# A change to a kernel

A Trainium2 kernel in raw Bass. Each change is traced through the code before it is run; then its result is given, and at the end why.

## The inputs

From the reference program:

~~~python
kernel_name = 'mk_xattn_ffn_d2_seqx_r2_1a0476'
~~~

The reference program's inputs, by name, type and shape:

~~~text
x: float32 [8, 100, 512]
ctx_768: float32 [8, 722, 384]
mask_BxS_bf1: bool [8, 100]
mask_BxS2_bf1: bool [8, 722]
mask_BxS2_bk0: bool [8, 722]
L0_xattn_Wq: float32 [512, 128]
L0_xattn_Wk: float32 [384, 128]
L0_xattn_Wv: float32 [384, 512]
L0_xattn_W_film_in: float32 [512, 1024]
L0_xattn_b_film_in: float32 [1024]
L0_xattn_W_film_out: float32 [512, 1024]
L0_xattn_b_film_out: float32 [1024]
L0_xattn_g_norm_in: float32 [512]
L0_xattn_b_norm_in: float32 [512]
L0_xattn_g_norm_out: float32 [512]
L0_xattn_b_norm_out: float32 [512]
L0_xattn_g_ffn: float32 [512]
L0_xattn_b_ffn: float32 [512]
L0_xattn_W1: float32 [512, 2048]
L0_xattn_b1: float32 [2048]
L0_xattn_W2: float32 [2048, 512]
L0_xattn_b2: float32 [512]
L0_xattn_log_dt: float32 [512]
L0_xattn_A_re: float32 [512, 64]
L0_xattn_A_im: float32 [512, 64]
L0_xattn_C_re: float32 [512, 64]
L0_xattn_C_im: float32 [512, 64]
L0_xattn_D_skip: float32 [512]
L0_xattn_mod_gate: float32 []
L0_ffn_gate_w: float32 [8, 512]
L0_ffn_gate_b: float32 [8]
L0_ffn_w1: float32 [8, 512, 2048]
L0_ffn_b1: float32 [8, 2048]
L0_ffn_w2: float32 [8, 2048, 512]
L0_ffn_b2: float32 [8, 512]
L1_xattn_ln_x_g: float32 [384]
L1_xattn_ln_x_b: float32 [384]
L1_xattn_ln_l_g: float32 [512]
L1_xattn_ln_l_b: float32 [512]
L1_xattn_qn_g: float32 [64]
L1_xattn_kn_g: float32 [64]
L1_xattn_Wq: float32 [512, 512]
L1_xattn_Wkv: float32 [1024, 384]
L1_xattn_Wlkv: float32 [1024, 512]
L1_xattn_Wo: float32 [512, 512]
L1_xattn_bo: float32 [512]
L1_ffn_Wg: float32 [512, 8]
L1_ffn_W1: float32 [8, 512, 2048]
L1_ffn_b1: float32 [8, 2048]
L1_ffn_W2: float32 [8, 2048, 512]
L1_ffn_b2: float32 [8, 512]
~~~

## The kernel

This version passes the check below. Parts that the changes do not touch are left out, as marked.

~~~python
from contextlib import ExitStack
import numpy as np
import concourse.bass as bass
from concourse import mybir
F32 = mybir.dt.float32
I32 = mybir.dt.int32
U8 = mybir.dt.uint8
ACT = mybir.ActivationFunctionType
ALU = mybir.AluOpType
AX = mybir.AxisListType
B, T, D = 8, 100, 512
NTOK = B * T
JCTX = J = 722
DC = 384
KD, KJ, KC = D // 128, (J + 127) // 128, DC // 128
JTAIL = J - 128 * (KJ - 1)
H0, DH0, TOPK = 4, 32, 32
H1, DH1 = 8, 64
# ... lines 19 to 24 stand in the diff
LA = T // LB
FLOOR = -1.0e30
GONE = -3.0e38
ROUND = 12582912.0
class Steps:
    def __init__(self, sem, names, ahead=0):
        self.sem, self.names, self.ahead = sem, list(names), ahead
        self.value = {n: k + 1 for k, n in enumerate(self.names)}
        assert len(self.value) == len(self.names)
        self.next = 0
    def __call__(self, name, rnd=0):
        return self.sem, (rnd + self.ahead) * len(self.names) + self.value[name]
    def done(self, name):
        assert self.names[self.next % len(self.names)] == name, (name, self.names[self.next % len(self.names)])
        self.next += 1
        return self.sem, 1
# ... lines 41 to 59 left out
def norm_vector(dve, pre, V, A, src, dst, st, mv, rs, gain=None, shift=None):
    for b in range(B):
        dve.bn_stats(st[:, b, :], src[:, b, :]).then_inc(*V.done(f"{pre}stats{b}"))
    for b in range(B):
        dve.wait_ge(*V(f"{pre}stats{b}"))
        dve.bn_aggr(mv[:, b, :], st[:, b, :]).then_inc(*V.done(f"{pre}mean{b}"))
    dve.wait_ge(*A(f"{pre}std"))
    dve.reciprocal(rs[:, 1, :], rs[:, 0, :]).then_inc(*V.done(f"{pre}rstd"))
    dve.wait_ge(*V(f"{pre}rstd"))
    for b in range(B):
        dve.tensor_scalar(dst[:, b, :], src[:, b, :], mv[:, b, 0:1], rs[:, 1, b:b + 1],
                          ALU.subtract, ALU.mult).then_inc(*V.done(f"{pre}centred{b}"))
    if gain is not None:
        for b in range(B):
            dve.wait_ge(*V(f"{pre}centred{b}"))
            dve.tensor_tensor(dst[:, b, :], dst[:, b, :], gain, ALU.mult).then_inc(*V.done(f"{pre}scaled{b}"))
        for b in range(B):
            dve.wait_ge(*V(f"{pre}scaled{b}"))
            dve.tensor_tensor(dst[:, b, :], dst[:, b, :], shift, ALU.add).then_inc(*V.done(f"{pre}shifted{b}"))
def norm_scalar(act, pre, V, A, mv, rs, eps):
    act.wait_ge(*V(f"{pre}mean{B - 1}"))
    act.activation(rs[:, 0, :], mv[:, :, 1], ACT.Sqrt, bias=eps[0:T, 0:1]).then_inc(*A.done(f"{pre}std"))
def turn_names():
    return [f"turned{b}" for b in range(B)]
# ... lines 84 to 91 left out
def turn_scalar(act, P, A, ps, dst):
    for b in range(B):
        act.wait_ge(*P(f"turned{b}"))
        act.activation(dst[:, :, b * T:(b + 1) * T], ps[:, b % 2, 0:KD * T].rearrange("p (k t) -> p k t", k=KD),
                       ACT.Copy).then_inc(*A.done(f"turned{b}"))
class Core:
    def __init__(self, nc, ctx, stage):
        self.nc, self.ctx, self.stage = nc, ctx, stage
    def sb(self, name, shape, dt=F32):
        return self.ctx.enter_context(self.nc.sbuf_tensor(f"{self.stage}_{name}", shape, dt))
    def ps(self, name, shape, dt=F32):
        return self.ctx.enter_context(self.nc.psum_tensor(f"{self.stage}_{name}", shape, dt))
    def sem(self, name):
        return self.ctx.enter_context(self.nc.semaphore(f"{self.stage}_{name}"))
    def block(self):
        return self.ctx.enter_context(self.nc.Block())
def stage_s4d_kernel(nc, I, G):
    with ExitStack() as ctx:
        c = Core(nc, ctx, "kern")
        ND = D // 128
        logdt, dt = c.sb("logdt", [128, ND]), c.sb("dt", [128, ND])
        Are, Aim, Cre, Cim = (c.sb(n, [128, ND, NS]) for n in ("Are", "Aim", "Cre", "Cim"))
        R, TH, EX = (c.sb(n, [128, ND, NS]) for n in ("R", "TH", "EX"))
# ... lines 115 to 123 left out
        PT = c.sb("PT", [128, LB, 128])
# ... lines 125 to 135 left out
        P0 = Steps(c.sem("pool_consts"), GN)
# ... lines 137 to 140 left out
        V = Steps(c.sem("vector"), VN)
        A = Steps(c.sem("scalar"), ["dt", "ex", "sin", "cos"])
# ... lines 143 to 148 left out
        VL = Steps(c.sem("powers"), LN, ahead=1)
        NQ = (LA + 3) // 4
        PL = Steps(c.sem("table_turn"), [f"q{i}" for i in range(NQ)] + ["p", "k"], ahead=1)
        AL = Steps(c.sem("table_copy"), [f"q{i}" for i in range(NQ)] + ["p", "k"], ahead=1)
        PF = Steps(c.sem("transform"), ["f"])
        VF = Steps(c.sem("response"), ["kr", "ki"])
        block = c.block()
        @block.sync
        def _(sp):
            sp.dma_start(G.X[:], I["x"].rearrange("b t d -> t b d")).then_inc(s_in, 16)
# ... lines 159 to 161 left out
            sp.dma_start(G.ident[:], I["ident"]).then_inc(s_in, 16)
# ... lines 163 to 183 left out
        def _(act):
# ... lines 185 to 187 left out
            act.activation(EX[:], R[:], ACT.Exp).then_inc(*A.done("ex"))
# ... lines 189 to 192 left out
            act.sem_inc(AL.sem, len(AL.names))
            act.wait_ge(*P0("qt0"))
            with act.Fori(0, ND) as t:
                for i in range(NQ):
                    n = min(4, LA - 4 * i)
                    act.wait_ge(*PL(f"q{i}", t))
                    act.activation(QT[:, :, :, 4 * i:4 * i + n].rearrange("p g e a -> p a e g"),
                                   pq[:, i % 3, 0:n * 128].rearrange("p (a e g) -> p a e g", a=n, e=4),
                                   ACT.Copy).then_inc(*AL.done(f"q{i}"))
                act.wait_ge(*PL("p", t))
                act.activation(PT[:], pq[:, 3, :].rearrange("p (a d) -> p a d", a=LB),
                               ACT.Copy).then_inc(*AL.done("p"))
                act.wait_ge(*PL("k", t))
                act.activation(KK[:, bass.ds(t, 1), :, :, :].rearrange("p o g e b -> p (o g e b)"), pk[:],
                               ACT.Copy).then_inc(*AL.done("k"))
        @block.vector
        def _(dve):
            tt, ts, stt = dve.tensor_tensor, dve.tensor_scalar, dve.scalar_tensor_tensor
# ... lines 211 to 260 left out
            dve.tensor_reduce(farf[:], far8[:], AX.XY, ALU.max).then_inc(*V.done("far"))
# ... lines 262 to 265 left out
                def step(ins, name):
                    ins.then_inc(*VL.done(name))
                    dve.wait_ge(*VL(name, t))
# ... lines 269 to 318 left out
        def _(pe):
            pe.sem_inc(PL.sem, len(PL.names))
            pe.wait_ge(s_in, 32)
            with pe.Fori(0, ND) as t:
# ... lines 323 to 336 left out
                pt = PT[:].rearrange("p b (e g) -> p e b g", e=4)
# ... lines 338 to 349 left out
def stage_topk_attention(nc, I, G):
    with ExitStack() as ctx:
# ... lines 352 to 357 left out
        S, R = c.sb("S", [T, H0, J]), c.sb("R", [T, H0, J])
# ... lines 359 to 365 left out
        pt = c.ps("pt", [128, 2, 512])
# ... lines 367 to 371 left out
        V = Steps(c.sem("norm"), norm_vec_names("", False) + ["tmf", "tmq"])
        P = Steps(c.sem("x_turned"), turn_names() + ["q0", "q1"])
        A = Steps(c.sem("x_copied"), ["std"] + turn_names() + ["q0", "q1"])
# ... lines 375 to 527 left out
def stage_film_conv(nc, I, G):
    with ExitStack() as ctx:
# ... lines 530 to 545 left out
        py = c.ps("py", [128, 2, 512])
        s_w, s_k = c.sem("weights_in"), c.sem("consts_in")
        V = Steps(c.sem("vector"), norm_vec_names("", True)
# ... lines 549 to 551 left out
        A = Steps(c.sem("scalar"), ["std"] + [f"c{i}" for i in range(8)])
        P = Steps(c.sem("tensor"), [f"c{i}" for i in range(8)] + [f"f{b}" for b in range(B)]
                  + [f"{n}{b}" for b in range(B) for n in ("d", "o", "i")])
        GP = Steps(c.sem("pool"), [f"r{b}" for b in range(B)])
# ... lines 556 to 569 left out
        def _(pool):
            pool.wait_ge(*V("b4"))
            for b in range(B):
                pool.tensor_tensor(G.Y[:, b, :], G.N[:, b, :], bf[:, 3, :], ALU.add).then_inc(*GP.done(f"r{b}"))
        @block.vector
        def _(dve):
            tt, ts, stt = dve.tensor_tensor, dve.tensor_scalar, dve.scalar_tensor_tensor
            dve.wait_ge(s_k, 160)
            norm_vector(dve, "", V, A, G.N, X1, st, mv, rs, gain[:], shift[:])
            ts(bf[:, 0, :], bf[:, 0, :], mg[:, 0:1], 1.0, ALU.mult, ALU.add).then_inc(*V.done("b0"))
            ts(bf[:, 1, :], bf[:, 1, :], mg[:, 0:1], None, ALU.mult).then_inc(*V.done("b1"))
            ts(bf[:, 2, :], bf[:, 2, :], mg[:, 0:1], 1.0, ALU.mult, ALU.add).then_inc(*V.done("b2"))
            ts(bf[:, 3, :], bf[:, 3, :], mg[:, 0:1], None, ALU.mult).then_inc(*V.done("b3"))
# ... lines 583 to 595 left out
            for b in range(B):
# ... lines 597 to 602 left out
                dve.wait_ge(*GP(f"r{b}"))
# ... lines 604 to 608 left out
                tt(U[:, 1, :], py[0:T, b % 2, :], U[:, 0, :], ALU.mult).then_inc(*V.done(f"ox{b}"))
# ... lines 610 to 612 left out
                tt(G.Y[:, b, :], G.Y[:, b, :], U[:, 1, :], ALU.add).then_inc(*V.done(f"oz{b}"))
        @block.scalar
        def _(act):
            norm_scalar(act, "", V, A, mv, rs, G.eps)
            for i in range(8):
                act.wait_ge(*P(f"c{i}"))
                act.activation(cT[:, i // 2, (i % 2) * 400:(i % 2 + 1) * 400], pc[:, i % 2, 0:400],
                               ACT.Copy).then_inc(*A.done(f"c{i}"))
# ... lines 621 to 656 left out
def stage_mlp(nc, I, G):
    with ExitStack() as ctx:
# ... lines 659 to 661 left out
        b1 = c.sb("b1", [128, KF])
        W1, W2 = c.sb("W1", [128, KD, FF]), c.sb("W2", [128, KF, D])
        HT = c.sb("HT", [128, KF, NTOK])
        pt = c.ps("pt", [128, 2, 512])
        ph = c.ps("ph", [128, 4, 512])
        py = c.ps("py", [128, 2, 512])
        s_w1, s_w2, s_k = c.sem("w1_in"), c.sem("w2_in"), c.sem("consts_in")
        NH = 2 * KF
        V = Steps(c.sem("vector"), norm_vec_names("f", True) + [f"{n}{b}" for b in range(B) for n in ("y", "z")]
                  + norm_vec_names("o", True) + [f"x{b}" for b in range(B)])
        A = Steps(c.sem("scalar"), ["fstd"] + turn_names() + [f"h{i}" for i in range(NH)] + ["ostd"])
        P = Steps(c.sem("tensor"), turn_names() + [f"h{i}" for i in range(NH)] + [f"y{b}" for b in range(B)])
        block = c.block()
        @block.sync
        def _(sp):
            for i, n in enumerate(("g_ffn", "b_ffn", "g_out", "b_out", "b2")):
                sp.dma_start(rows[:, i, :], row_bcast(I[n], T)).then_inc(s_k, 16)
            sp.dma_start(b1[:], I["b1"]).then_inc(s_k, 16)
            sp.dma_start(W1[:], I["W1"].rearrange("(k p) n -> p k n", p=128)).then_inc(s_w1, 16)
            sp.dma_start(W2[:], I["W2"].rearrange("(k p) n -> p k n", p=128)).then_inc(s_w2, 16)
        @block.vector
        def _(dve):
            dve.wait_ge(s_k, 96)
            norm_vector(dve, "f", V, A, G.Y, G.N, st, mv, rs, rows[:, 0, :], rows[:, 1, :])
            for b in range(B):
                dve.wait_ge(*P(f"y{b}"))
                dve.tensor_tensor(G.Y[:, b, :], py[0:T, b % 2, :], G.Y[:, b, :], ALU.add).then_inc(*V.done(f"y{b}"))
                dve.wait_ge(*V(f"y{b}"))
                dve.tensor_tensor(G.Y[:, b, :], G.Y[:, b, :], rows[:, 4, :], ALU.add).then_inc(*V.done(f"z{b}"))
            dve.wait_ge(*V(f"z{B - 1}"))
            norm_vector(dve, "o", V, A, G.Y, G.N, st, mv, rs, rows[:, 2, :], rows[:, 3, :])
            for b in range(B):
                dve.wait_ge(*V(f"oshifted{b}"))
                dve.tensor_tensor(G.X[:, b, :], G.X[:, b, :], G.N[:, b, :], ALU.add).then_inc(*V.done(f"x{b}"))
        @block.scalar
        def _(act):
            norm_scalar(act, "f", V, A, mv, rs, G.eps)
            turn_scalar(act, P, A, pt, G.XT)
            for i in range(NH):
                act.wait_ge(*P(f"h{i}"))
                act.activation(HT[:, i // 2, (i % 2) * 400:(i % 2 + 1) * 400], ph[:, i % 4, 0:400], ACT.Gelu,
                               bias=b1[:, i // 2:i // 2 + 1]).then_inc(*A.done(f"h{i}"))
            norm_scalar(act, "o", V, A, mv, rs, G.eps)
        @block.tensor
        def _(pe):
            turn_tensor(pe, P, A, lambda b: V(f"fshifted{b}"), G.N, pt, G.ident)
            pe.wait_ge(*A(f"turned{B - 1}"))
            pe.wait_ge(s_w1, 16)
            for i in range(NH):
# ... lines 711 to 713 left out
                for k in range(KD):
                    ins = pe.matmul(ph[:, i % 4, 0:400], W1[:, k, f * 128:(f + 1) * 128],
# ... lines 716 to 718 left out
            pe.wait_ge(s_w2, 16)
            for b in range(B):
                if b >= 2:
                    pe.wait_ge(*V(f"y{b - 2}"))
                for f in range(KF):
# ... lines 724 to 730 stand in the diff
        Wg = c.sb("Wg", [128, KD, E])
        bgr = c.sb("bgr", [T, E])
        iom8 = c.sb("iom8", [T, E])
        tri, ones = c.sb("tri", [T, T]), c.sb("ones", [T, T])
        trash = c.sb("trash", [T, 2, B])
        L, EX, Q1, Q2 = (c.sb(n, [T, B, E]) for n in ("L", "EX", "Q1", "Q2"))
        oh = c.sb("oh", [T, 2, B, E])
        pre = c.sb("pre", [T, 2, B + 1, E])
        mx, idx = c.sb("mx", [T, 2, B]), c.sb("idx", [T, 2, B])
        pos, kp, fs, fg = (c.sb(n, [T, 2, B]) for n in ("pos", "kp", "fs", "fg"))
        sm, t1, t2 = (c.sb(n, [T, B]) for n in ("sm", "t1", "t2"))
        put = c.sb("put", [T, 2, B], I32)
# ... lines 743 to 748 stand in the diff
            if n:
                names += ["hide", "mx1"]
            names += [f"{x}{n}" for x in ("eq", "c", "idx", "oh")]
        for n in range(top):
            names += [f"pre{n}_{b}" for b in range(B + 1)]
        names += ["all"] if top == 2 else []
        for n in range(top):
            names += [f"{x}{n}" for x in ("cum", "pos", "pos1", "keep", "base", "slot", "tr", "trk", "tra", "put",
# ... lines 757 to 765 stand in the diff
        def _(sp):
            sp.dma_start(Wg[:], wg.rearrange("(k p) e -> p k e", p=128)).then_inc(s_k, 16)
            sp.dma_start(bgr[:], row_bcast(bg, T)).then_inc(s_k, 16)
            sp.dma_start(iom8[:], row_bcast(I["iota_m8"], T)).then_inc(s_k, 16)
# ... lines 770 to 775 stand in the diff
                pool.wait_ge(*V(f"put{n}"))
                for b in range(B):
                    pool.indirect_dma_start(xe[:, :], bass.IndirectOffsetOnAxis(ap=put[:, n, b:b + 1], axis=0),
                                            G.N[:, b, :], None).then_inc(s_out, 16)
            pool.wait_ge(s_out, 16 * top * B)
        @block.vector
        def _(dve):
            tt, ts, stt = dve.tensor_tensor, dve.tensor_scalar, dve.scalar_tensor_tensor
            def step(ins, name):
                ins.then_inc(*V.done(name))
                dve.wait_ge(*V(name))
            norm_vector(dve, "", V, A, G.X, G.N, st, mv, rs)
            dve.wait_ge(s_k, 96)
            dve.wait_ge(*P("logits"))
            step(tt(L[:], pl[:, 0:B * E].rearrange("p (b e) -> p b e", e=E), over_b(bgr[:]), ALU.add), "logit")
            step(dve.tensor_reduce(mx[:, 0], L[:], AX.X, ALU.max), "mx0")
# ... lines 792 to 812 left out
            for n in range(top):
                dve.wait_ge(*P(f"cum{n}"))
# ... lines 815 to 819 left out
                step(tt(fs[:, n], fg[:, n], pos[:, n], ALU.add), f"slot{n}")
# ... lines 821 to 826 left out
                step(dve.tensor_copy(G.slot[:, n], fg[:, n]), f"get{n}")
            step(dve.reciprocal(G.wt[:, 0], sm[:]), "g0")
            if top == 2:
# ... lines 830 to 832 left out
                step(tt(t1[:], G.wt[:, 0], G.wt[:, 1], ALU.add), "dsum")
                step(ts(t1[:], t1[:], 1e-9, None, ALU.add), "den")
                step(dve.reciprocal(t1[:], t1[:]), "rden")
                step(tt(G.wt[:, 0], G.wt[:, 0], t1[:], ALU.mult), "w0")
# ... lines 837 to 842 stand in the diff
            turn_scalar(act, P, A, pt, G.XT)
            act.wait_ge(*V("sub"))
            act.activation(EX[:], EX[:], ACT.Exp).then_inc(*A.done("exp"))
            if top == 2:
# ... lines 847 to 849 left out
        def _(pe):
            turn_tensor(pe, P, A, lambda b: V(f"centred{b}"), G.N, pt, G.ident)
            pe.wait_ge(s_k, 96)
            pe.wait_ge(*A(f"turned{B - 1}"))
            for b in range(B):
                for k in range(KD):
                    ins = pe.matmul(pl[:, b * E:(b + 1) * E], G.XT[:, k, b * T:(b + 1) * T], Wg[:, k, :],
                                    start=k == 0, stop=k == KD - 1)
            ins.then_inc(*P.done("logits"))
            for n in range(top):
                pe.wait_ge(*V("all" if top == 2 else f"pre{n}_{B}"))
                flat = lambda a: a.rearrange("p b e -> p (b e)")
# ... lines 862 to 874 stand in the diff
        XE = c.sb("XE", [R, NT, D])
# ... lines 876 to 922 stand in the diff
                                             ALU.mult, ALU.add).then_inc(*VG.done(f"x{n}_{b}"))
        @block.scalar
# ... lines 925 to 979 stand in the diff
                    if n:
                        pool.wait_ge(*VG(f"x{n - 1}_{b}"))
                    pool.indirect_dma_start(got[:, b, :], None, ye[:, :],
                                            bass.IndirectOffsetOnAxis(ap=G.slot[:, n, b:b + 1], axis=0)).then_inc(s_g, 16)
def stage_latents(nc, I, G):
    with ExitStack() as ctx:
        c = Core(nc, ctx, "lat")
        st, mv, rs = c.sb("st", [T, B, 6]), c.sb("mv", [T, B, 2]), c.sb("rs", [T, 2, B])
        rows = c.sb("rows", [T, 2, D])
        Wq, Wl = c.sb("Wq", [128, KD, D]), c.sb("Wl", [128, KD, 2 * D])
        gam = c.sb("gam", [128, 3])
        SQ = c.sb("SQ", [T, 2, D])
        QK = c.sb("QK", [T, 2, D])
        ss = c.sb("ss", [T, 2, 3, H1])
        pt = c.ps("pt", [128, 2, 512])
        pq = c.ps("pq", [128, 3, 512])
        s_w, s_k = c.sem("weights_in"), c.sem("consts_in")
        V = Steps(c.sem("vector"), norm_vec_names("x", False) + norm_vec_names("l", True) + ["gg", "gs"]
                  + [f"{n}{i}_{b}" for b in range(B) for i in range(2) for n in ("ss", "fl", "rn", "n")])
        A = Steps(c.sem("scalar"), ["xstd", "lstd"] + turn_names()
                  + [f"{n}_{b}" for b in range(B) for n in ("sq0", "sq1", "nm0", "nm1", "v", "t0", "t1")])
        P = Steps(c.sem("tensor"), turn_names() + [f"{n}_{b}" for b in range(B) for n in ("q", "k", "v", "t0", "t1")])
# ... lines 1002 to 1036 left out
        def _(act):
# ... lines 1038 to 1041 left out
            for b in range(B):
# ... lines 1043 to 1051 left out
                act.activation(G.VL[:, b, :], pq[0:T, 2, :], ACT.Copy).then_inc(*A.done(f"v_{b}"))
# ... lines 1053 to 1081 left out
def stage_attention(nc, I, G, name, J0, near):
    J = JCTX - J0
    KJ = (J + 127) // 128
    JTAIL = J - 128 * (KJ - 1)
    JA = J + T
    NP = (JA + 511) // 512
    PJ, HJ = J // NP, JA // NP
    with ExitStack() as ctx:
# ... lines 1090 to 1106 left out
        S, Pr = (G.N[:].rearrange("p b d -> p (b d)")[:, o:o + 2 * JA].rearrange("p (i j) -> p i j", i=2)
                 for o in (0, 2048))
        PT = c.sb("PT", [128, 2, KJ + 1, T])
# ... lines 1110 to 1120 left out
        whole = KJ if JTAIL == 128 else KJ - 1
        tiles = [(j * 128, 128) for j in range(KJ - 1)] + [((KJ - 1) * 128, JTAIL), (J, T)]
# ... lines 1123 to 1127 left out
        V0 = Steps(c.sem("vector_start"), ["tail", "lm"])
# ... lines 1129 to 1132 left out
        P = Steps(c.sem("tensor"), order + ["ot", "y"], ahead=1)
        A = Steps(c.sem("scalar"), ["q", "std"] + [f"x{k}{g}" for k, g in turns] + [f"v{j}" for j in range(KJ)]
                  + [f"{n}{p}" for p in range(KD) for n in ("sq", "nm")]
                  + [f"{n}{h}" for h in heads for n in (("e", "ta", "tb", "tc") if whole < KJ else ("e", "ta", "tc"))] + ["ot"], ahead=1)
        V = Steps(c.sem("vector"), [f"st{j}" for j in range(KJ)] + [f"mv{j}" for j in range(KJ)] + ["rs"]
# ... lines 1138 to 1140 left out
        GP = Steps(c.sem("pool"), ["kl", "vl"], ahead=1)
        block = c.block()
        @block.sync
        def _(sp):
# ... lines 1145 to 1150 left out
            with mine(sp):
                with sp.Fori(0, B) as b:
                    sp.wait_ge(*V(f"c{KJ - 1}", b - 1))
                    rows = I["ctx"][bass.ds(b, 1), J0:JCTX, :].rearrange("o j c -> (o j) c")
                    sp.dma_start(CR[:, 0:whole, :], rows[0:128 * whole, :].rearrange("(k p) c -> p k c", p=128)).then_inc(s_cr, 16)
# ... lines 1156 to 1158 left out
                    sp.sem_inc(s_here, 1)
                    sp.dma_start(mask8[:], I["kmask"][bass.ds(b, 1), J0:JCTX].to_broadcast((T, J))).then_inc(s_m, 16)
        @block.gpsimd
        def _(pool):
            with mine(pool):
                pool.sem_inc(GP.sem, 2)
                with pool.Fori(0, B) as b:
                    pool.wait_ge(*P(f"s{H1 - 1}", b - 1))
                    pool.tensor_copy(KT[:, :, J:JA], G.KL[:, :, bass.ds(b * T, T)]).then_inc(*GP.done("kl"))
                    pool.wait_ge(*P(f"o{H1 - 1}", b - 1))
                    pool.tensor_copy(Vv[0:T, KJ, :], G.VL[:, bass.ds(b, 1), :].rearrange("p o d -> p (o d)")).then_inc(*GP.done("vl"))
        @block.vector
        def _(dve):
            dve.memset(CR[64:128, KJ - 1, :], 0.0).then_inc(*V0.done("tail"))
            dve.memset(maskf[:, J:JA], 0.0).then_inc(*V0.done("lm"))
            with mine(dve):
                dve.sem_inc(V.sem, len(V.names))
                with dve.Fori(0, B) as b:
# ... lines 1177 to 1179 left out
                    for j in range(KJ):
                        dve.wait_ge(*V(f"st{j}", b))
                        dve.sem_inc(s_here, 1)
# ... lines 1183 to 1203 left out
                    for h in heads:
# ... lines 1205 to 1207 left out
                        dve.sem_inc(s_here, 1)
# ... lines 1209 to 1224 left out
        def _(act):
            with mine(act):
                act.sem_inc(A.sem, len(A.names))
                act.wait_ge(s_w, 80)
                with act.Fori(0, B) as b:
                    act.wait_ge(*P(f"s{H1 - 1}", b - 1))
                    act.activation(QTb[:], G.QL[:, :, bass.ds(b * T, T)], ACT.Copy).then_inc(*A.done("q"))
                    act.wait_ge(*V(f"mv{KJ - 1}", b))
                    act.activation(rs[:, 0, :], mv[:, :, 1], ACT.Sqrt, bias=G.eps[:, 0:1]).then_inc(*A.done("std"))
                    for n, (k, g) in enumerate(turns):
# ... lines 1235 to 1238 left out
                        act.activation(CT[:, k, lo * 128:hi * 128], pa[:, turns.index((k, g)) % 2, 0:(hi - lo) * 128], ACT.Identity,
                                       scale=gx[:, 0, k:k + 1], bias=gx[:, 1, k:k + 1]).then_inc(*A.done(f"x{k}{g}"))
                    for j in range(KJ):
# ... lines 1242 to 1244 left out
                        act.activation(Vv[:, j, :], pb[:, j % 2, :], ACT.Copy).then_inc(*A.done(f"v{j}"))
# ... lines 1246 to 1250 left out
                    for h in heads:
# ... lines 1252 to 1259 left out
                        pt = PT[:, h % 2]
                        act.activation(pt[:, 0:whole, :], pa[:, 0, 0:whole * T].rearrange("p (k t) -> p k t", t=T),
                                       ACT.Copy).then_inc(*A.done(f"ta{h}"))
                        if whole < KJ:
                            i, s = at(KJ - 1)
                            act.activation(pt[0:JTAIL, KJ - 1, :], pa[0:JTAIL, i, s], ACT.Copy).then_inc(*A.done(f"tb{h}"))
                        i, s = at(KJ)
                        act.activation(pt[0:T, KJ, :], pa[0:T, i, s], ACT.Copy).then_inc(*A.done(f"tc{h}"))
                    act.wait_ge(*P("ot", b))
                    act.activation(OT[:], pb[:, 0, 0:KD * T].rearrange("p (k t) -> p k t", t=T), ACT.Copy).then_inc(*A.done("ot"))
        @block.tensor
        def _(pe):
            pe.sem_inc(P.sem, len(P.names))
            pe.wait_ge(s_w, 80)
            def scores(h, b):
                r = slice(64 * (h % 2), 64 * (h % 2) + 64)
                if h == 0:
                    pe.wait_ge(*V(f"kt{KD - 1}", b))
                    pe.wait_ge(*GP("kl", b))
# ... lines 1279 to 1285 left out
            with mine(pe):
                with pe.Fori(0, B) as b:
# ... lines 1288 to 1317 left out
                    for h in heads:
# ... lines 1319 to 1328 left out
                        if h == 0:
                            pe.wait_ge(*GP("vl", b))
# ... lines 1331 to 1344 left out
def stage_store(nc, out, G):
    with ExitStack() as ctx:
        c = Core(nc, ctx, "store")
# ... lines 1348 to 1350 left out
        def _(sp):
            sp.dma_start(out.rearrange("b t d -> t b d"), G.X[:]).then_inc(s_out, 16)
            sp.wait_ge(s_out, 16)
class Shared:
    pass
def build(nc, I, out, upto=99):
    with ExitStack() as ctx:
        c = Core(nc, ctx, "g")
        G = Shared()
        G.X, G.N, G.Y = c.sb("X", [T, B, D]), c.sb("N", [T, B, D]), c.sb("Y", [T, B, D])
# ... lines 1361 to 1367 stand in the diff
        G.ye1 = nc.dram_tensor("results1", (E * CAP1, D), F32, kind="Internal").ap()
        with ExitStack() as part:
            p = Core(nc, part, "g0")
            G.Kf = p.sb("Kf", [NFREQ, 2, D])
            G.cpT = p.sb("cpT", [128, KC, NTOK])
            stage_s4d_kernel(nc, I, G)
            if upto >= 1:
                stage_topk_attention(nc, I, G)
                stage_film_conv(nc, I, G)
# ... lines 1377 to 1384 stand in the diff
                G.QL, G.KL = p.sb("QL", [128, KD, NTOK]), p.sb("KL", [128, KD, NTOK])
                G.VL = p.sb("VL", [T, B, D])
                stage_latents(nc, I, G)
# ... lines 1388 to 1395 stand in the diff
    ang = np.pi * np.outer(l, f) / T
    weight = np.where((f == 0) | (f == T), 1.0, 2.0)[:, None] / (2 * T)
    fold = np.zeros((4, 32, LB, 2, NFREQ))
    for a in range(LA):
# ... lines 1400 to 1403 left out
    return {
        "ident": np.eye(128), "dft_fold": fold.reshape(128, LB, 2, NFREQ),
        "Fc": np.cos(ang), "Fs": np.sin(ang),
        "Gc": weight * np.cos(ang).T, "Gn": -weight * np.cos(ang).T, "Gs": weight * np.sin(ang).T,
        "iota_m8": np.arange(E) - 8.0, "tri": np.triu(np.ones((T, T))), "ones": np.ones((T, T)),
        "trash1": np.stack([E * CAP0 + t, E * CAP0 + t], 1),
        "trash2": np.stack([E * CAP1 + t, E * CAP1 + NTOK + t], 1),
        "pair": np.kron(np.eye(2), np.ones((DH1, DH1))), "zero8": np.zeros(E),
    }
def layout(x):
# ... lines 1414 to 1417 left out
    a = {
# ... lines 1419 to 1427 left out
        "W1": x[L0 + "W1"], "b1": x[L0 + "b1"].reshape(KF, 128).T, "W2": x[L0 + "W2"], "b2": x[L0 + "b2"],
        "gate_wT": x["L0_ffn_gate_w"].T, "gate_b": x["L0_ffn_gate_b"],
        "e0_w1": x["L0_ffn_w1"], "e0_b1": by_p(x["L0_ffn_b1"]), "e0_w2": x["L0_ffn_w2"], "e0_b2": x["L0_ffn_b2"],
        "ln_x": np.stack([x[L1 + "ln_x_g"].reshape(KC, 128).T, x[L1 + "ln_x_b"].reshape(KC, 128).T], 1),
        "ln_l_g": x[L1 + "ln_l_g"], "ln_l_b": x[L1 + "ln_l_b"], "qn_g": x[L1 + "qn_g"].reshape(DH1, 1), "kn_g": x[L1 + "kn_g"].reshape(DH1, 1),
        "WqT": x[L1 + "Wq"].T, "WkvT": x[L1 + "Wkv"].T, "WlkvT": x[L1 + "Wlkv"].T, "WoT": x[L1 + "Wo"].T,
        "bo": x[L1 + "bo"],
        "Wg": x["L1_ffn_Wg"], "e1_w1": x["L1_ffn_W1"], "e1_b1": by_p(x["L1_ffn_b1"]), "e1_w2": x["L1_ffn_W2"],
        "e1_b2": x["L1_ffn_b2"],
    }
# ... lines 1438 to 1444 stand in the diff
    nc = _bacc.Bacc("TRN2", target_bir_lowering=False, num_devices=1)
    arrays, I = {}, {}
    for name, a in layout({n: np.asarray(v) for n, v in inputs.items()}).items():
        arrays[f"in_{name}_dram"] = a
        I[name] = nc.dram_tensor(f"in_{name}_dram", a.shape, mybir.dt.from_np(a.dtype), kind="ExternalInput").ap()
    out = nc.dram_tensor("out_0_dram", (B, T, D), F32, kind="ExternalOutput").ap()
    build(nc, I, out, UPTO)
    r = _run(nc, [arrays], core_ids=[0])
    return r.results[0]["out_0_dram"]
~~~

## The check

Each version is built for the chip and then run in the instruction-level simulator with its race detector on. The run must end, and the outputs must be finite and agree with the reference within bounds. A version can fail by a data race, a semaphore race, a deadlock, NaN or inf, wrong values, a read of memory that it has not written, or a refusal by the build. The simulator fills memory that was never written with NaN and refuses most reads of bytes that still belong to an earlier tile.

## Change 1, to the kernel above

~~~diff
--- before.py
+++ after.py
@@ -19,6 +19,7 @@
 JNEAR = 2 * 128
 FF, KF = 2048, 16
 E, CAP0, CAP1 = 8, 125, 400
+WIDTHS = (128, 160, 192, 240, 288, 400)
 NS = 64
 NFREQ = T + 1
 LB = 4
@@ -724,7 +725,7 @@
                     ins = pe.matmul(py[0:T, b % 2, :], HT[:, f, b * T:(b + 1) * T], W2[:, f, :],
                                     start=f == 0, stop=f == KF - 1)
                 ins.then_inc(*P.done(f"y{b}"))
-def stage_router(nc, I, G, top, wg, bg, cap, xe):
+def stage_router(nc, I, G, top, wg, bg, cap, xe, first, w1, w2):
     with ExitStack() as ctx:
         c = Core(nc, ctx, f"route{top}")
         st, mv, rs = c.sb("st", [T, B, 6]), c.sb("mv", [T, B, 2]), c.sb("rs", [T, 2, B])
@@ -743,6 +744,7 @@
         pt = c.ps("pt", [128, 2, 512])
         pl = c.ps("pl", [T, 512])
         pp = c.ps("pp", [T, 2, 512])
+        over, level = c.sb("over", [1, len(WIDTHS) - 1, E]), c.sb("level", [1, E])
         s_k, s_out = c.sem("consts_in"), c.sem("rows_out")
         names = norm_vec_names("", False) + ["logit", "mx0", "sub", "sum"]
         for n in range(top):
@@ -757,9 +759,10 @@
                                           "pk", "sg", "get")]
         names += ["g0"] + (["g1d"] if top == 2 else []) + (["g1", "dsum", "den", "rden", "w0", "w1"] if top == 2 else [])
         names += [f"wk{n}" for n in range(top)]
+        names += ([f"over{i}" for i in range(len(WIDTHS) - 1)] + ["level", "level_i"]) if top == 2 else []
         V = Steps(c.sem("vector"), names)
         A = Steps(c.sem("scalar"), ["std"] + turn_names() + ["exp"] + (["exp1"] if top == 2 else []))
-        P = Steps(c.sem("tensor"), turn_names() + ["logits"] + [f"cum{n}" for n in range(top)])
+        P = Steps(c.sem("tensor"), turn_names() + ["logits"] + [f"cum{n}" for n in range(top)] + (["count"] if top == 2 else []))
         block = c.block()
         bb = lambda col: over_d(col, E)
         @block.sync
@@ -770,6 +773,8 @@
             sp.dma_start(tri[:], I["tri"]).then_inc(s_k, 16)
             sp.dma_start(ones[:], I["ones"]).then_inc(s_k, 16)
             sp.dma_start(trash[:], I[f"trash{top}"]).then_inc(s_k, 16)
+            sp.dma_start(first.W1[:], w1[0].rearrange("(k p) f -> p k f", p=128)).then_inc(first.s_w1, 16)
+            sp.dma_start(first.W2[:], w2[0].rearrange("(k p) f -> p k f", p=128)).then_inc(first.s_w2, 16)
         @block.gpsimd
         def _(pool):
             for n in range(top):
@@ -837,6 +842,12 @@
                 step(tt(G.wt[:, 1], G.wt[:, 1], t1[:], ALU.mult), "w1")
             for n in range(top):
                 step(tt(G.wt[:, n], G.wt[:, n], kp[:, n], ALU.mult), f"wk{n}")
+            if top == 2:
+                dve.wait_ge(*P("count"))
+                for i, w in enumerate(WIDTHS[:-1]):
+                    step(ts(over[:, i, :], pp[0:1, 0, 128:128 + E], w + 0.5, None, ALU.is_ge), f"over{i}")
+                step(dve.tensor_reduce(level[:], over[:].rearrange("p i e -> p e i"), AX.X, ALU.add), "level")
+                step(dve.tensor_copy(G.level[:], level[:]), "level_i")
         @block.scalar
         def _(act):
             norm_scalar(act, "", V, A, mv, rs, G.eps)
@@ -862,13 +873,24 @@
                 pe.matmul(pp[:, n, 0:B * E], tri[:], flat(oh[:, n]), start=True, stop=False)
                 pe.matmul(pp[:, n, 0:B * E], ones[:], flat(pre[:, n, 0:B, :]), start=False,
                           stop=True).then_inc(*P.done(f"cum{n}"))
-def stage_experts(nc, I, G, top, func, w1, b1, w2, b2, cap, xe, ye):
-    NT = (cap + 127) // 128
-    R = cap // NT
-    assert R * NT == cap
+            if top == 2:
+                pe.wait_ge(*V("cum0"))
+                for n in range(top):
+                    ins = pe.matmul(pp[0:1, 0, 128:128 + E], ones[:, 0:1], pre[:, n, B, :], start=n == 0, stop=n == top - 1)
+                ins.then_inc(*P.done("count"))
+class FirstWeights:
+    def __init__(self, c):
+        self.W1, self.W2 = c.sb("W1", [128, KD, FF]), c.sb("W2", [128, KF, D])
+        self.s_w1, self.s_w2 = c.sem("w1_in"), c.sem("w2_in")
+def stage_experts(nc, I, G, top, func, w1, b1, w2, b2, cap, xe, ye, first, widths):
+    rows_of = [min(128, cap - o) for o in range(0, cap, 128)]
+    NT, R = len(rows_of), rows_of[0]
+    whole = NT if rows_of[-1] == R else NT - 1
+    NX = 16 if whole == NT else 32
+    tiles = lambda w: range((w + 127) // 128)
     with ExitStack() as ctx:
         c = Core(nc, ctx, f"ffn{top}")
-        W1, W2 = c.sb("W1", [128, KD, FF]), c.sb("W2", [128, KF, D])
+        W1, W2, s_w1, s_w2 = first.W1, first.W2, first.s_w1, first.s_w2
         b1c = c.sb("b1c", [128, E, KF])
         b1e = c.sb("b1e", [128, KF])
         b2r = c.sb("b2r", [R, D])
@@ -876,47 +898,68 @@
         XET = c.sb("XET", [128, KD, cap])
         HT = c.sb("HT", [128, KF, cap])
         Y = c.sb("Y", [R, NT, D])
-        got = c.sb("got", [T, B, D])
+        got = G.Y
         pt = c.ps("pt", [128, 2, 512])
         ph = c.ps("ph", [128, 4, 512])
         py = c.ps("py", [128, 2, 512])
-        s_w1, s_w2, s_b1, s_b2, s_x, s_y, s_g = (c.sem(n) for n in ("w1_in", "w2_in", "b1_in", "b2_in", "rows_in",
-                                                                  "rows_out", "gathered"))
+        s_b1, s_b2, s_x, s_y, s_g = (c.sem(n) for n in ("b1_in", "b2_in", "rows_in", "rows_out", "gathered"))
         s_free = c.sem("results_free")
         P = Steps(c.sem("tensor"), [f"t{k}" for k in range(KD)] + [f"h{f}" for f in range(KF)]
                   + [f"y{n}" for n in range(NT)], ahead=1)
         A = Steps(c.sem("scalar"), ["b1"] + [f"t{k}" for k in range(KD)] + [f"h{f}" for f in range(KF)], ahead=1)
         V = Steps(c.sem("vector"), [f"y{n}" for n in range(NT)], ahead=1)
+        GP = Steps(c.sem("pool"), ["ht0"])
         VG = Steps(c.sem("combined"), [f"x{n}_{b}" for n in range(top) for b in range(B)])
         block = c.block()
-        xe_v = xe[0:E * cap, :].rearrange("(e n r) d -> e r n d", e=E, n=NT)
-        ye_v = ye.rearrange("(e n r) d -> e r n d", e=E, n=NT)
+        def by_width(eng, e, S, body):
+            if len(widths) == 1:
+                body(widths[0])
+                return
+            level = eng.value_load(G.level[0:1, bass.ds(e, 1)], min_val=0, max_val=len(widths) - 1)
+            start = S.next
+            for i, w in enumerate(widths):
+                S.next = start
+                with eng.If(level == i):
+                    body(w)
         @block.sync
         def _(sp):
+            xe_v = xe[0:E * cap, :].rearrange("(e r) d -> e r d", e=E)
+            def load_rows(e):
+                one = xe_v[e].rearrange("o r d -> (o r) d")
+                sp.dma_start(XE[:, 0:whole, :], one[0:R * whole, :].rearrange("(n r) d -> r n d", n=whole)).then_inc(s_x, 16)
+                if whole < NT:
+                    sp.dma_start(XE[0:rows_of[-1], whole, :], one[R * whole:cap, :]).then_inc(s_x, 16)
             sp.dma_start(b1c[:], b1).then_inc(s_b1, 16)
-            with sp.Fori(0, E) as e:
-                one = bass.ds(e, 1)
-                sp.wait_ge(*P(f"t{KD - 1}", e - 1))
-                sp.dma_start(XE[:], xe_v[one].rearrange("o r n d -> r (o n) d")).then_inc(s_x, 16)
-                sp.wait_ge(*P(f"h{KF - 1}", e - 1))
+            load_rows(slice(0, 1))
+            sp.dma_start(b2r[:], b2[0:1, :].to_broadcast((R, D))).then_inc(s_b2, 16)
+            with sp.Fori(0, E - 1) as e:
+                one = bass.ds(e + 1, 1)
+                sp.wait_ge(*P(f"t{KD - 1}", e))
+                load_rows(one)
+                sp.wait_ge(*P(f"h{KF - 1}", e))
                 sp.dma_start(W1[:], w1[one].rearrange("o (k p) f -> p (o k) f", p=128)).then_inc(s_w1, 16)
-                sp.wait_ge(*V(f"y{NT - 1}", e - 1))
+                sp.wait_ge(*P(f"y{NT - 1}", e))
+                sp.dma_start(W2[:], w2[one].rearrange("o (k p) f -> p (o k) f", p=128)).then_inc(s_w2, 16)
+                sp.wait_ge(*V(f"y{NT - 1}", e))
                 sp.dma_start(b2r[:], b2[one, :].to_broadcast((R, D))).then_inc(s_b2, 16)
-                sp.wait_ge(*P(f"y{NT - 1}", e - 1))
-                sp.dma_start(W2[:], w2[one].rearrange("o (k p) f -> p (o k) f", p=128)).then_inc(s_w2, 16)
         @block.vector
         def _(dve):
             dve.sem_inc(V.sem, len(V.names))
-            dve.sem_inc(s_free, 1)
             with dve.Fori(0, E) as e:
                 dve.wait_ge(s_free, e + 1)
                 dve.wait_ge(s_b2, 16 * e + 16)
-                for n in range(NT):
-                    dve.wait_ge(*P(f"y{n}", e))
-                    dve.tensor_tensor(Y[:, n, :], py[0:R, n % 2, :], b2r[:], ALU.add).then_inc(*V.done(f"y{n}"))
+                def add_bias(w):
+                    for n in range(NT):
+                        dve.wait_ge(*P(f"y{n}", e))
+                        r = rows_of[n]
+                        if n in tiles(w):
+                            dve.tensor_tensor(Y[0:r, n, :], py[0:r, n % 2, :], b2r[0:r, :], ALU.add).then_inc(*V.done(f"y{n}"))
+                        else:
+                            dve.sem_inc(*V.done(f"y{n}"))
+                by_width(dve, e, V, add_bias)
             for n in range(top):
-                dve.wait_ge(s_g, 16 * B * (n + 1))
                 for b in range(B):
+                    dve.wait_ge(s_g, 16 * (B * n + b + 1))
                     if n:
                         dve.wait_ge(*VG(f"x{n - 1}_{b}"))
                     dve.scalar_tensor_tensor(G.X[:, b, :], got[:, b, :], G.wt[:, n, b:b + 1], G.X[:, b, :],
@@ -925,55 +968,70 @@
         def _(act):
             act.sem_inc(A.sem, len(A.names))
             act.wait_ge(s_b1, 16)
+            act.wait_ge(*GP("ht0"))
             with act.Fori(0, E) as e:
                 act.wait_ge(*A(f"h{KF - 1}", e - 1))
                 act.activation(b1e[:], b1c[:, bass.ds(e, 1), :].rearrange("p o f -> p (o f)"), ACT.Copy).then_inc(*A.done("b1"))
-                for k in range(KD):
-                    act.wait_ge(*P(f"t{k}", e))
-                    act.activation(XET[:, k, :], pt[:, k % 2, 0:cap], ACT.Copy).then_inc(*A.done(f"t{k}"))
-                act.wait_ge(*A("b1", e))
-                act.wait_ge(*P(f"y{NT - 1}", e - 1))
-                for f in range(KF):
-                    act.wait_ge(*P(f"h{f}", e))
-                    act.activation(HT[:, f, :], ph[:, f % 4, 0:cap], func, bias=b1e[:, f:f + 1]).then_inc(*A.done(f"h{f}"))
+                def columns(w):
+                    for k in range(KD):
+                        act.wait_ge(*P(f"t{k}", e))
+                        act.activation(XET[:, k, 0:w], pt[:, k % 2, 0:w], ACT.Copy).then_inc(*A.done(f"t{k}"))
+                    act.wait_ge(*A("b1", e))
+                    act.wait_ge(*P(f"y{NT - 1}", e - 1))
+                    for f in range(KF):
+                        act.wait_ge(*P(f"h{f}", e))
+                        act.activation(HT[:, f, 0:w], ph[:, f % 4, 0:w], func, bias=b1e[:, f:f + 1]).then_inc(*A.done(f"h{f}"))
+                by_width(act, e, A, columns)
         @block.tensor
         def _(pe):
             pe.sem_inc(P.sem, len(P.names))
             with pe.Fori(0, E) as e:
-                pe.wait_ge(s_x, 16 * e + 16)
-                for k in range(KD):
-                    if k >= 2:
-                        pe.wait_ge(*A(f"t{k - 2}", e))
+                pe.wait_ge(s_x, NX * e + NX)
+                def products(w):
+                    for k in range(KD):
+                        if k >= 2:
+                            pe.wait_ge(*A(f"t{k - 2}", e))
+                        for n in tiles(w):
+                            r = min(128, w - 128 * n)
+                            ins = pe.transpose(pt[:, k % 2, n * 128:n * 128 + r], XE[0:r, n, k * 128:(k + 1) * 128],
+                                               G.ident[0:r, 0:r])
+                        ins.then_inc(*P.done(f"t{k}"))
+                    pe.wait_ge(*A(f"t{KD - 1}", e))
+                    pe.wait_ge(s_w1, 16 * e + 16)
+                    for f in range(KF):
+                        if f >= 4:
+                            pe.wait_ge(*A(f"h{f - 4}", e))
+                        for k in range(KD):
+                            ins = pe.matmul(ph[:, f % 4, 0:w], W1[:, k, f * 128:(f + 1) * 128], XET[:, k, 0:w],
+                                            start=k == 0, stop=k == KD - 1)
+                        ins.then_inc(*P.done(f"h{f}"))
+                    pe.wait_ge(s_w2, 16 * e + 16)
+                    pe.wait_ge(*A(f"h{KF - 1}", e))
                     for n in range(NT):
-                        ins = pe.transpose(pt[:, k % 2, n * R:(n + 1) * R], XE[:, n, k * 128:(k + 1) * 128],
-                                           G.ident[0:R, 0:R])
-                    ins.then_inc(*P.done(f"t{k}"))
-                pe.wait_ge(*A(f"t{KD - 1}", e))
-                pe.wait_ge(s_w1, 16 * e + 16)
-                for f in range(KF):
-                    if f >= 4:
-                        pe.wait_ge(*A(f"h{f - 4}", e))
-                    for k in range(KD):
-                        ins = pe.matmul(ph[:, f % 4, 0:cap], W1[:, k, f * 128:(f + 1) * 128], XET[:, k, :],
-                                        start=k == 0, stop=k == KD - 1)
-                    ins.then_inc(*P.done(f"h{f}"))
-                pe.wait_ge(s_w2, 16 * e + 16)
-                pe.wait_ge(*A(f"h{KF - 1}", e))
-                for n in range(NT):
-                    if n >= 2:
-                        pe.wait_ge(*V(f"y{n - 2}", e))
-                    else:
-                        pe.wait_ge(*V(f"y{NT - 1}", e - 1))
-                    for f in range(KF):
-                        ins = pe.matmul(py[0:R, n % 2, :], HT[:, f, n * R:(n + 1) * R], W2[:, f, :],
-                                        start=f == 0, stop=f == KF - 1)
-                    ins.then_inc(*P.done(f"y{n}"))
+                        if n not in tiles(w):
+                            pe.sem_inc(*P.done(f"y{n}"))
+                            continue
+                        if n >= 2:
+                            pe.wait_ge(*V(f"y{n - 2}", e))
+                        else:
+                            pe.wait_ge(*V(f"y{NT - 1}", e - 1))
+                        for f in range(KF):
+                            ins = pe.matmul(py[0:rows_of[n], n % 2, :], HT[:, f, n * 128:n * 128 + rows_of[n]], W2[:, f, :],
+                                            start=f == 0, stop=f == KF - 1)
+                        ins.then_inc(*P.done(f"y{n}"))
+                by_width(pe, e, P, products)
         @block.gpsimd
         def _(pool):
+            pool.memset(Y[:], 0.0).then_inc(s_free, 1)
+            pool.memset(HT[:], 0.0).then_inc(*GP.done("ht0"))
+            ye_v = ye.rearrange("(e r) d -> e r d", e=E)
             with pool.Fori(0, E) as e:
                 pool.wait_ge(*V(f"y{NT - 1}", e))
-                pool.dma_start(ye_v[bass.ds(e, 1)].rearrange("o r n d -> r (o n) d"), Y[:]).then_inc(s_y, 16)
-                pool.wait_ge(s_y, 16 * e + 16)
+                one = ye_v[bass.ds(e, 1)].rearrange("o r d -> (o r) d")
+                pool.dma_start(one[0:R * whole, :].rearrange("(n r) d -> r n d", n=whole), Y[:, 0:whole, :]).then_inc(s_y, 16)
+                if whole < NT:
+                    pool.dma_start(one[R * whole:cap, :], Y[0:rows_of[-1], whole, :]).then_inc(s_y, 16)
+                pool.wait_ge(s_y, NX * e + NX)
                 pool.sem_inc(s_free, 1)
             for n in range(top):
                 for b in range(B):
@@ -1361,7 +1419,7 @@
         G.XT = c.sb("XT", [128, KD, NTOK])
         G.ident, G.eps = c.sb("ident", [128, 128]), c.sb("eps", [128, 1])
         G.slot, G.wt = c.sb("slot", [T, 2, B], I32), c.sb("wt", [T, 2, B])
-        G.far, G.count = c.sb("far", [1, 1], I32), c.sb("count", [1, E], I32)
+        G.far, G.level = c.sb("far", [1, 1], I32), c.sb("level", [1, E], I32)
         G.xe0 = nc.dram_tensor("rows0", (E * CAP0 + NTOK, D), F32, kind="Internal").ap()
         G.ye0 = nc.dram_tensor("results0", (E * CAP0, D), F32, kind="Internal").ap()
         G.xe1 = nc.dram_tensor("rows1", (E * CAP1 + 2 * NTOK, D), F32, kind="Internal").ap()
@@ -1377,8 +1435,11 @@
         if upto >= 1:
             stage_mlp(nc, I, G)
         if upto >= 2:
-            stage_router(nc, I, G, 1, I["gate_wT"], I["gate_b"], CAP0, G.xe0)
-            stage_experts(nc, I, G, 1, ACT.Relu, I["e0_w1"], I["e0_b1"], I["e0_w2"], I["e0_b2"], CAP0, G.xe0, G.ye0)
+            with ExitStack() as part:
+                first = FirstWeights(Core(nc, part, "experts1"))
+                stage_router(nc, I, G, 1, I["gate_wT"], I["gate_b"], CAP0, G.xe0, first, I["e0_w1"], I["e0_w2"])
+                stage_experts(nc, I, G, 1, ACT.Relu, I["e0_w1"], I["e0_b1"], I["e0_w2"], I["e0_b2"], CAP0, G.xe0, G.ye0,
+                              first, (CAP0,))
         if upto >= 3:
             with ExitStack() as part:
                 p = Core(nc, part, "g1")
@@ -1388,8 +1449,11 @@
                 stage_attention(nc, I, G, "near", J - JNEAR, True)
                 stage_attention(nc, I, G, "attn", 0, False)
         if upto >= 4:
-            stage_router(nc, I, G, 2, I["Wg"], I["zero8"], CAP1, G.xe1)
-            stage_experts(nc, I, G, 2, ACT.Gelu, I["e1_w1"], I["e1_b1"], I["e1_w2"], I["e1_b2"], CAP1, G.xe1, G.ye1)
+            with ExitStack() as part:
+                first = FirstWeights(Core(nc, part, "experts2"))
+                stage_router(nc, I, G, 2, I["Wg"], I["zero8"], CAP1, G.xe1, first, I["e1_w1"], I["e1_w2"])
+                stage_experts(nc, I, G, 2, ACT.Gelu, I["e1_w1"], I["e1_b1"], I["e1_w2"], I["e1_b2"], CAP1, G.xe1, G.ye1,
+                              first, WIDTHS)
         stage_store(nc, out, G)
 def constants():
     l, f = np.arange(T), np.arange(NFREQ)
@@ -1438,7 +1502,7 @@
     a = {n: c(v) for n, v in a.items()}
     a.update({n: c(v.astype(np.float32)) for n, v in constants().items()})
     return a
-UPTO = 99
+UPTO = 4
 def kernel(**inputs):
     import concourse.bacc as _bacc
     from concourse.bass_utils import run_bass_kernel_spmd as _run
~~~

### Trace

1. Hunks in order.
   - `WIDTHS` gives six column counts.
   - The router takes `first, w1, w2`, and gains `over` [1,5,8], `level` [1,8], the names `over0..4`, `level`, `level_i`, and `count` on P.
   - Router sync queue: prefetch of expert 0 into `first.W1` and `first.W2`.
   - Router vector and tensor: a count matmul into `pp[0:1, 0, 128:136]`, five comparisons, a reduce, and a copy to `G.level`.
   - Experts: tiles become 128, 128, 128, 16 rows for cap 400. `got` becomes `G.Y`. `by_width` wraps the bodies in `If`. Row, weight and bias loads are reordered. Skipped tiles use a bare `sem_inc`. The gather wait becomes `16 * (B * n + b + 1)`. Pool clears Y and HT.
   - `build`: `G.level` replaces `G.count`, and both router/expert pairs get a `FirstWeights`. `UPTO` goes from 99 to 4.

2. Space. W1 and W2 are 32 KiB each and now live through the router as well, whose own tensors are small. In the second expert stage: X, N, Y 48 KiB, XT 12.5, weights 64, XE 8, XET 6.25, HT 25, Y 8. That is about 172 KiB plus small tensors. The 16 KiB `got` is gone. This is well under the usable 208 KiB.

3. Is the count right? `level` counts the widths w with count >= w + 0.5. A count of 200 passes 128, 160 and 192, so level is 3 and the width is 240. A count above 288 gives level 5, width 400. The sum of `pre[:, n, B, :]` needs each n's total at index B. The lines that fill `pre` and do `all` are left out. If the second half also carried the first total, the count would only be too large and the width wider, which is harmless.

4. PSUM of the count matmul. Its `start` clears has_written bits in bank 0 of `pp`, where cum0 has already finished. PE waits `V("cum0")`, whose body is left out, though its name marks the step that takes in the bank. DVE waits `P("count")` before the comparisons. M is 1, the operands are SBUF and the output is PSUM, all legal.

5. Prefetch. `first.s_w1` reaches 16 from the router, and later loads add 16 for e = 1..7. PE waits `16 * e + 16`, so 16, 32, ..., 128. Each next W1 load waits `P(h15, e)`, and each W2 load waits `P(y3, e)`. Only one load is in flight on each semaphore. This closes.

6. Row loads for cap 400: NT = 4, R = 128, whole = 3, NX = 32. The two loads add 32, and PE waits 32, 64, ..., 256. The pair for e+1 is issued after `t3` of e, which follows PE's wait for the pair of e. Full totals are awaited, so this closes. For cap 125: NT = 1, R = 125, NX = 16, the same shapes as before.

7. Unwritten HT columns. At width 160, tile 1 reads HT columns 128..255, while ACT wrote 0..159. Pool's `memset(HT[:])` increments GP, ACT waits `GP("ht0")`, and PE waits `A(h15)`. The remaining columns are zero or from an earlier expert, and a column only affects its own output row. Rows past the count are not selected by kept slots. This closes.

8. Y and `s_free`. Pool's memset gives 1 and DVE waits e + 1 = 1. After the store of e, pool waits `NX * e + NX` and adds 1. The full total is awaited before each reuse. This closes.

9. Skipped tiles: which increment can meet `P(y0)`? At width 128, PE issues 16 matmuls, the last with `.then_inc(*P.done("y0"))`, then `pe.sem_inc(*P.done("y1"))` and the same for y2 and y3. No wait stands between. The Trainium skill's PSUM page states that a sequencer-only increment waits only for dispatch of earlier instructions, not their completion. PE has waited `A(h15)`, so the count stands at the value of h15. The bare increment for y1 can raise it to the value of y0 while the matmuls still run. DVE's `dve.wait_ge(*P("y0", e))` then passes and reads `py[0:128, 0, :]` during the write.
   - At 240 the exposed wait is y1 (tiles 0 and 1 are real, y2 and y3 bare). At 288 it is y2. Only 400 has no bare increment.
   - 1600 choices over 8 experts average 200 before any drops, so widths below 400 are to be expected.
   - Waits for y3 need all four increments and stay sound, so reuse of W2 and HT is ordered.

10. DVE's bare increments: at widths up to 240 the consumers wait for `V(y3)`, the full set. PE's `V(y{n-2})` is used only at widths 288 and 400, where V's y0 and y1 are real and in order; at 288 DVE's bare y3 comes only after its wait for `P(y3)`, which PE issues after its wait for `V(y0)`. This closes.

11. `by_width` counters: `S.next = start` before each branch, and each branch calls `done` on the same names, skipped ones included. Totals per trip match on P, A and V, so no deadlock is found. `G.level` is written by `level_i` in the router's block, before the experts' block.

12. Gather into `got = G.Y`. Pool issues for n = 0 eight `indirect_dma_start` into `got[:, b, :]`, all `.then_inc(s_g, 16)`, with no wait between them. DVE previously waited 128, the total of everything issued so far; the n = 1 gathers wait `VG(x0_b)` and so came after it. Now DVE waits 16 for b = 0, 32 for b = 1, up to 128 for b = 7.
   - Can other increments meet 16? The Trainium skill's DMA page says that each of up to 16 engines posts +1 on its own, and that two DMAs in flight sharing a semaphore let a wait pass early.
   - With b = 0 at 12 engines and b = 1 at 4, the count is 16 and the wait passes while part of `got[:, 0, :]` is still missing. DVE then reads stale `G.Y`.
   - Middle trip b = 3: the wait for 64 can be met by increments of gathers 4..7. Last trip b = 7: 128 is the total of n = 0 when top is 1.
   - With top 2, `pool.wait_ge(*VG("x0_0"))` releases gather n = 1, b = 0 after the first combine. Its increments also fall into the waits of n = 0, so even 128 is no longer exact.
   - The finding holds in the first expert stage too, where top is 1 and every width is 125.

13. `G.Y` as `got`: the MLP's reads of it are in an earlier block, and within the stage only gather and combine touch it. WAR for n = 1 is held by `VG(x0_b)`. No separate fault.

14. `UPTO = 4` still runs every stage up to `upto >= 4` and the store, so the output is complete.

15. Weighing. No build refusal, deadlock or unwritten read was found. Two waits can be met by the wrong increments: `s_g` from the first expert stage on, and `P(y)` at narrow widths in the second. The first in program order is `dve.wait_ge(s_g, 16 * (B * n + b + 1))`, with eight gathers in flight on one semaphore. It depends on no data. Data races follow from it, but the cause seen at the wait is a semaphore that different increments can satisfy. The forecast is a semaphore race.

Verdict before the run: it fails with a semaphore race (chance of passing: 6 in 100).

### Result

The version failed with a semaphore race.

~~~text
SemaphoreRace: DVE (I-2832) waits for semaphore $149 ffn1_gathered >= 16, which can be met by Pool (I-3138) (incremented it to 16) and also by Pool (I-3159) (incremented it to 128): on hardware the wait may pass after either.
~~~

## Trying a fix

Step 12 found this fault: DVE (I-2832) waits for $149 ffn1_gathered >= 16, while Pool (I-3138) brings it to 16 and Pool (I-3159) to 128. Each in-flight `got[:, b, :]` needs its own count. Step 9's bare PE increments need the same care, by awaiting `y{n - 1}`.

~~~diff
--- before.py
+++ after.py
@@ -903,5 +903,6 @@
         ph = c.ps("ph", [128, 4, 512])
         py = c.ps("py", [128, 2, 512])
-        s_b1, s_b2, s_x, s_y, s_g = (c.sem(n) for n in ("b1_in", "b2_in", "rows_in", "rows_out", "gathered"))
+        s_b1, s_b2, s_x, s_y = (c.sem(n) for n in ("b1_in", "b2_in", "rows_in", "rows_out"))
+        s_g = [c.sem(f"gathered{b}") for b in range(B)]
         s_free = c.sem("results_free")
         P = Steps(c.sem("tensor"), [f"t{k}" for k in range(KD)] + [f"h{f}" for f in range(KF)]
@@ -960,5 +961,5 @@
             for n in range(top):
                 for b in range(B):
-                    dve.wait_ge(s_g, 16 * (B * n + b + 1))
+                    dve.wait_ge(s_g[b], 16 * (n + 1))
                     if n:
                         dve.wait_ge(*VG(f"x{n - 1}_{b}"))
@@ -1010,4 +1011,5 @@
                     for n in range(NT):
                         if n not in tiles(w):
+                            pe.wait_ge(*P(f"y{n - 1}", e))
                             pe.sem_inc(*P.done(f"y{n}"))
                             continue
@@ -1039,5 +1041,5 @@
                         pool.wait_ge(*VG(f"x{n - 1}_{b}"))
                     pool.indirect_dma_start(got[:, b, :], None, ye[:, :],
-                                            bass.IndirectOffsetOnAxis(ap=G.slot[:, n, b:b + 1], axis=0)).then_inc(s_g, 16)
+                                            bass.IndirectOffsetOnAxis(ap=G.slot[:, n, b:b + 1], axis=0)).then_inc(s_g[b], 16)
 def stage_latents(nc, I, G):
     with ExitStack() as ctx:
~~~

Each gather semaphore now has one DMA in flight: its second gather follows `VG(x0_b)`, which follows the wait for 16. A bare `y{n}` increment now follows completion of the last real tile; tile 0 is always real, so `y{n - 1}` exists and no cycle forms. Seven semaphores are added, with the total in use not printed. The branches on `G.level` and the left-out count lines, hidden until now, are the main remaining risk. Chance of passing: 72 in 100.

The patched version passed the check.

The run covers both repairs together, the gather semaphores and the wait before the bare increment, and not on a chip; neither was tested alone, and the message named only the gather wait. Whether narrow widths ran is not shown. The patch cures the fault and keeps the per-`b` overlap. It gives up PE running past a skipped tile before the preceding product ends. "needs its own count" is too strong: waiting for `16 * B * (n + 1)` would also do. No further place is shown.

## Why change 1 failed

The deciding rule is in the Trainium skill's DMA page: DMAs finish engine by engine and unordered, so with several DMAs in flight together on a shared semaphore a partial total of them names no DMA. The kernel before the change waited `16 * B * (n + 1)`, the total of everything issued, and `x0_b`, which releases the n = 1 gathers, came after it. A chip would be harmed: the DVE could combine rows of `G.Y` not yet replaced.

The trace in hindsight. Step 12 decided it. Step 9 found a second fault, which no run reported by itself, and is false twice, through completeness. "At 240 the exposed wait is y1": y0 is exposed too, as both bare increments can fire while the 32 matmuls run. "At 288 it is y2": y1 is exposed too, because the bare y3 can supply its value. Step 10's close holds for full totals, and the patched version passed with DVE's bare increments as they were. Steps 3 and 4 rested on left-out lines.

To carry over. When a wait for the total of several in-flight DMAs on one semaphore is split into per-DMA thresholds, give each DMA its own semaphore, or keep the wait for the total. Where a skipped tile is replaced by a bare `sem_inc`, look for waits on the value of an earlier step: the bare increment must be ordered after such a wait, or after the increments that the wait counts. A wait for the full total needs no such order inside the round.
